# A change to a kernel

A Trainium2 kernel in raw Bass. Each change is traced through the code before it is run; then its result is given, and at the end why.

## The inputs

From the reference program:

~~~python
kernel_name = 'mk_xattn_ffn_d1_seqx_r4_cef4a8'
~~~

The reference program's inputs, by name, type and shape:

~~~text
x: float32 [16, 256, 512]
ctx_2048: float32 [16, 256, 512]
L0_xattn_Wq: float32 [256, 256]
L0_xattn_bq: float32 [256]
L0_xattn_Wk: float32 [256, 256]
L0_xattn_bk: float32 [256]
L0_xattn_Wv: float32 [256, 256]
L0_xattn_bv: float32 [256]
L0_xattn_Wo: float32 [256, 256]
L0_xattn_bo: float32 [256]
L0_ffn_A: float32 [8, 64, 512]
L0_ffn_B: float32 [8, 512, 64]
L0_ffn_Wr: float32 [8, 512]
L0_ffn_br: float32 [8]
~~~

## The kernel

This version passes the check below. Parts that the changes do not touch are left out, as marked.

~~~python
from contextlib import ExitStack
import concourse.bass as bass
from concourse import mybir
F32 = mybir.dt.float32
F32R = mybir.dt.float32r
ALU = mybir.AluOpType
ACT = mybir.ActivationFunctionType
X_AXIS = mybir.AxisListType.X
P = 128
BATCHES, C, T = 16, 256, 512
HEADS, KC = 16, 16
SCALE = float(KC) ** -0.5
E, R, D = 8, 64, 512
EPS = 1e-5
CH = C // P
DCH = D // P
QUADS = HEADS // 4
PIECES = T // P
STEPS = QUADS * PIECES
LAG = 6
UNITS = 4 * STEPS
SPLIT_ROWS = 96
FULL_ROWS = SPLIT_ROWS + 2
NORM = 14
QUAD_NORM = [0, 3, 7, 10]
ROUTE = 10
BLOCKS = T // 32
PADS_BEFORE = [0, 2, 4, 7, 10]
V_ROW = 3 * (KC + 1) + 32
BANK_TURNS = [
# ... lines 31 to 34 left out
FIRST_TILE_OUT = [(1, 1), (2, 0), (2, 1), (2, 3), (3, 0), (3, 1)]
SECOND_TILE_OUT = [(3, 3), (4, 0), (4, 1), (4, 3), (5, 0), (5, 1)]
Q0, K0, V0 = [(5, 3), (6, 0), (6, 1)], [(6, 3), (7, 0), (7, 1)], [(8, 3), (9, 0), (9, 1)]
Q1, K1, V1 = [(7, 3), (8, 0), (8, 1)], [(11, 3), (12, 0), (12, 1)], [(13, 0), (13, 1)]
TURN_MAX = [(4, 1), (8, 1), (12, 1)]
OUT0, OUT1 = [(9, 3), (10, 0), (10, 1)], [(10, 3), (11, 0), (11, 1)]
FIRST_FULL, LAST_FULL = 3, BATCHES - 3
class Iteration:
    def __init__(self, b, looped=False):
        self.b, self.looped = b, looped
    def live(self, offset):
        return self.looped or 0 <= self.b + offset < BATCHES
def counts(n):
    return not isinstance(n, int) or n > 0
def stand_alone(eng, sem):
    eng.sem_inc(sem, 1)
def run_iterations(eng, body):
    for b in range(-1, FIRST_FULL):
        body(Iteration(b))
    with eng.Fori(FIRST_FULL, LAST_FULL + 1) as b:
        body(Iteration(b, looped=True))
    for b in range(LAST_FULL + 1, BATCHES + 2):
        body(Iteration(b))
def xattn_experts(nc, x, ctx_in, wq_t, wk_t, wv_t, wo_t, bq, bk, bv, bo, a_t, b_t, wr_t, br, out):
    with ExitStack() as stack:
        def sb(name, shape, dt=F32):
            return stack.enter_context(nc.sbuf_tensor(name, shape, dt))
        def bank(name):
            return stack.enter_context(nc.psum_tensor(name, [P, 512], F32))
        def sem(name):
            return stack.enter_context(nc.semaphore(name))
        def split(name, shape):
            return sb(f"{name}_hi", shape, F32R), sb(f"{name}_lo", shape, F32R)
# ... lines 68 to 104 left out
        xn2_t_parts = hidden_t_parts = split("turned_rows", [P, CH, DCH, P])
        stats1 = sb("stats1", [P, CH, 6])
        mean_var1 = sb("mean_var1", [P, CH, 2])
        var_eps1 = sb("var_eps1", [P, CH])
        rstd1 = sb("rstd1", [P, CH])
# ... lines 110 to 180 left out
        y_done = sem("y_done")
        stats1_done = sem("stats1_done")
        var1_done = sem("var1_done")
        rstd1_done = sem("rstd1_done")
# ... lines 185 to 191 left out
        def heads_part(part, c):
            return xn_parts[part][:, 1, :] if c else heads0_parts[part][:, :]
        def quad_v(q):
            return v_ones[:, q, :, 0:4 * (KC + 1)].rearrange("p s (i k) -> p s i k", k=KC + 1)
# ... lines 196 to 212 left out
        def _(sp):
            def load_x(b):
                sp.dma_start(xn[:, :, :], x_view[b, :, :, :]).then_inc(x_in, 16)
            def load_ctx(b):
                sp.dma_start(ctx_raw[:, :, :], ctx_view[b, :, :, :]).then_inc(ctx_in_sem, 16)
# ... lines 218 to 227 left out
                def stack_part(to, part, places):
                    for n in places:
                        sp.dma_start(to[16 * n:16 * n + 16, heads, :].bitcast(F32),
                                     part[rows, c, :].bitcast(F32)).then_inc(stack_in[q], 16)
# ... lines 232 to 244 left out
            def stack_max(b, q):
                sp.wait_ge(max_lo_done, b * 4 + (q + 1))
                for n in range(2):
                    row = SPLIT_ROWS + n
                    to = q_stack[row:row + 1, 4 * q:4 * q + 4, :].rearrange("o h (s t) -> o (h s) t", t=P)
                    sp.dma_start(to.bitcast(F32), max_rows[:, n, :].bitcast(F32)).then_inc(max_rows_in[q], 16)
            def store(b, t):
                sp.wait_ge(y_done, b * 2 + (t + 1))
                stand_alone(sp, passed)
                sp.dma_start(out_view[b, :, t, :], y_out[:, t, :]).then_inc(out_stored[t], 16)
# ... lines 255 to 260 left out
            def iteration(it):
# ... lines 262 to 272 left out
                if it.live(-2):
                    store(b - 2, 1)
                if not it.looped and b == 1:
                    sp.wait_ge(weights_lo_done, len(first_splits))
                if it.live(-1):
# ... lines 278 to 296 left out
        def _(pool):
# ... lines 298 to 310 left out
            def set_zeros(to, q):
                nc.gpsimd.memset(to[0:SPLIT_ROWS, 4 * q:4 * q + 4, :].bitcast(F32), 0.0).then_inc(pads_set, 1)
            def set_ones(q):
                nc.gpsimd.memset(k_stack[SPLIT_ROWS:FULL_ROWS, 4 * q:4 * q + 4, :].bitcast(F32),
                                 1.0).then_inc(pads_set, 1)
            def set_pads(q):
                n = PADS_BEFORE[q]
                set_zeros(q_stack, q)
                pool.wait_ge(pads_set, n + 1)
                set_zeros(k_stack, q)
                pool.wait_ge(pads_set, n + 2)
                if q > 1:
                    set_ones(q)
                    pool.wait_ge(pads_set, n + 3)
# ... lines 325 to 327 left out
            def bias_v(b, q):
                pool.wait_ge(v_plain_done, b * 2 + 2)
                if counts(b * STEPS + (4 * q + 4 - STEPS)):
                    pool.wait_ge(pv_done, b * STEPS + (4 * q + 4 - STEPS))
                stand_alone(pool, passed)
                bias = bv_sb[:, 64 * q:64 * q + 64].rearrange("p (i k) -> p i k", k=KC)
                nc.gpsimd.tensor_tensor(
                    quad_v(q)[:, :, :, 0:KC], v_plain[:, :, 64 * q:64 * q + 64].rearrange("p s (i k) -> p s i k", k=KC),
                    bias.unsqueeze(1).to_broadcast([P, PIECES, 4, KC]), ALU.add).then_inc(v_ones_done, 1)
            def low_rest(raw, parts, c, need_sem, need, done):
                pool.wait_ge(need_sem, need)
                stand_alone(pool, passed)
                nc.gpsimd.tensor_tensor(parts[1][:, c, :], raw[:, c, :], parts[0][:, c, :],
                                        ALU.subtract).then_inc(done, 1)
            def heads_low(batch):
                pool.wait_ge(heads_hi_done, batch * 2 + 1)
                stand_alone(pool, passed)
                nc.gpsimd.tensor_tensor(heads_part(1, 0), heads_out[:, :], heads_part(0, 0),
                                        ALU.subtract).then_inc(heads_lo_done[0], 1)
            def split_ctx(batch):
                for c in range(CH):
                    low_rest(ctx_raw, ctx_parts, c, ctx_hi_done, batch * 2 + (c + 1), ctx_lo_done)
            def split_weights(splits, n):
                for (hi, lo), raw in splits:
                    pool.wait_ge(weights_hi_done, n + 1)
                    nc.gpsimd.tensor_tensor(lo[:, :, :], raw, hi[:, :, :], ALU.subtract).then_inc(weights_lo_done, 1)
                    n += 1
            def root(b, stats, mean_var, var_eps, rstd, stats_sem, need, var_sem, var_count, rstd_sem):
                pool.wait_ge(stats_sem, need)
                stand_alone(pool, passed)
                nc.gpsimd.tensor_scalar(var_eps, mean_var, EPS, None, ALU.add).then_inc(var_sem, 1)
                pool.wait_ge(var_sem, var_count)
                nc.gpsimd.tensor_tensor(rstd, var_eps, minus_half[:, 0:rstd.shape[1]],
                                        ALU.pow).then_inc(rstd_sem, 1)
# ... lines 362 to 376 left out
            def root1(batch):
                root(batch, stats1, mean_var1[:, :, 1], var_eps1[:, :], rstd1[:, :], stats1_done,
                     batch * 4 + 4, var1_done, batch + 1, rstd1_done)
            def iteration(it):
                b = it.b
                if not it.looped and b == 0:
                    first_iteration()
                    return
# ... lines 385 to 391 left out
                if it.live(-1):
                    heads_low(b - 1)
                if not it.looped and b == -1:
                    pool.wait_ge(rstd1_done, 1)
                    split_weights(first_splits, 0)
# ... lines 397 to 410 left out
        def _(act):
            def exps(batch, step, i):
                act.wait_ge(s2_ready, batch * UNITS + (4 * step + i + 1))
                if i == 0:
                    if counts(batch * STEPS + (step - 1)):
                        act.wait_ge(pv_done, batch * STEPS + (step - 1))
                nc.scalar.activation(probs[:, step % 2, i, :], s2_bank[i % 2][:, :], ACT.Exp,
                                     scale=SCALE).then_inc(exp_done, 1)
            def high_part(batch, name, hi, bias, chunk, n):
                act.wait_ge(qk_ready, batch * 4 + (n + 1))
                for q in (2 * chunk, 2 * chunk + 1):
                    if counts(batch * 96):
                        act.wait_ge(stack_in[q], batch * 96)
                nc.scalar.activation(hi[:, chunk, :], bank_of[name][:, :], ACT.Identity,
                                     bias=bias[:, chunk:chunk + 1]).then_inc(qk_hi_done, 1)
            def v_out(batch, half):
                act.wait_ge(v_ready, batch * 2 + (half + 1))
                if counts(batch * 4):
                    act.wait_ge(v_ones_done, batch * 4)
                nc.scalar.copy(v_plain[:, 2 * half:2 * half + 2, :].rearrange("p s c -> p (s c)"),
                               bank_of[f"v{half}"][:, :]).then_inc(v_plain_done, 1)
            def max_high(batch, q):
                act.wait_ge(max_turned, batch * 4 + (q + 1))
                if q:
                    act.wait_ge(max_rows_in[q - 1], batch * 32 + 32)
                else:
                    if counts(batch * 32):
                        act.wait_ge(max_rows_in[QUADS - 1], batch * 32)
                nc.scalar.copy(max_rows[:, 0, :], bank_of[f"max{q}"][0:4 * PIECES, 0:P]).then_inc(max_hi_done, 1)
            def x_turn(batch, t):
                act.wait_ge(x_turned, batch * 2 + (t + 1))
                if counts(batch * 2):
                    act.wait_ge(y_ready, batch * 2)
                nc.scalar.copy(xn2_t_parts[0][:, t, :, :].rearrange("p d r -> p (d r)"),
                               bank_of[f"x_turn{t}"][:, :]).then_inc(xn2_t_hi_done, 1)
            def hidden_turn(batch, t):
                act.wait_ge(hidden_turned, batch * 2 + (t + 1))
                act.wait_ge(hidden_ready, batch * 2 + 2)
                nc.scalar.copy(hidden_t_parts[0][:, t, :, :].rearrange("p d r -> p (d r)"),
                               bank_of[f"hidden_turn{t}"][:, :]).then_inc(hidden_t_hi_done, 1)
            def ctx_high(batch, c):
                act.wait_ge(ctx_in_sem, batch * 16 + 16)
                if counts(batch * 2):
                    act.wait_ge(v_ready, batch * 2)
                nc.scalar.copy(ctx_parts[0][:, c, :], ctx_raw[:, c, :]).then_inc(ctx_hi_done, 1)
            def xn_high(batch, c):
                act.wait_ge(xn_done, batch * 2 + (c + 1))
                if counts(batch * 4 - 1):
                    act.wait_ge(qk_ready, batch * 4 - 1)
                if counts(batch * 2 - 4):
                    act.wait_ge(out_ready, batch * 2 - 4)
                nc.scalar.copy(xn_parts[0][:, c, :], xn[:, c, :]).then_inc(xn_hi_done, 1)
            def heads_high(batch, c, last_use):
                act.wait_ge(norm_done, batch * NORM + (QUAD_NORM[2 * c + 1] + 4))
                if counts(batch * 2):
                    act.wait_ge(out_ready, batch * 2)
                if last_use:
                    act.wait_ge(qk_ready, batch * 4 + 11)
                nc.scalar.copy(heads_part(0, c), heads_out[:, :]).then_inc(heads_hi_done, 1)
            def split_weights(splits):
                for (hi, _), raw in splits:
                    nc.scalar.copy(hi[:, :, :], raw).then_inc(weights_hi_done, 1)
            def logits_out(batch):
                act.wait_ge(logits_ready, batch + 1)
                if counts(batch):
                    act.wait_ge(logit_turned, batch)
                nc.scalar.activation(logits_t[:, :], bank_of["logits"][0:E, 0:CH * P], ACT.Identity,
                                     bias=br_sb[:, 0:1]).then_inc(logits_t_done, 1)
            def logit_exp(batch):
                act.wait_ge(route_done, batch * ROUTE + 3)
                nc.scalar.activation(exp_logit[:, :, :], below_top[:, :, :], ACT.Exp).then_inc(exp_logit_done, 1)
            def iteration(it):
                b = it.b
                if not it.looped and b == 0:
                    act.wait_ge(later_weights_in, 16 * len(later_loads))
                    split_weights(later_splits)
                for s in range(STEPS):
                    for i in range(5):
# ... lines 489 to 507 left out
                        if it.live(1):
# ... lines 509 to 522 left out
                            if (s, i) == (13, 3):
                                v_out(b + 1, 1)
                        if not it.looped and b == 0 and (s, i) == (LAG, 0):
                            act.wait_ge(weights_lo_done, len(first_splits) + 3)
                        if i < 4 and s < LAG and it.live(-1):
                            exps(b - 1, s + STEPS - LAG, i)
                        if i < 4 and s >= LAG and it.live(0):
                            exps(b, s - LAG, i)
            act.wait_ge(first_weights_in, 16 * len(first_loads))
            split_weights(first_splits[:1])
            for c in range(CH):
                xn_high(0, c)
            split_weights(first_splits[1:2])
            for c in range(CH):
                ctx_high(0, c)
            split_weights(first_splits[2:])
            run_iterations(act, iteration)
        @block.vector
        def _(dve):
            def set_zeros(to):
                nc.vector.memset(to[0:SPLIT_ROWS, 0:4, :].bitcast(F32), 0.0).then_inc(first_zeros_set, 1)
            def row_max(batch, q, piece, i):
                dve.wait_ge(s1_ready, batch * UNITS + (16 * q + 4 * piece + i + 1))
                nc.vector.tensor_reduce(neg_max[:, q, i, piece:piece + 1], s1_bank[i % 2][:, :], X_AXIS, ALU.max,
                                        negate=True).then_inc(max_done, 1)
            def max_low(batch, q):
                dve.wait_ge(max_hi_done, batch * 4 + (q + 1))
                nc.vector.tensor_tensor(max_rows[:, 1, :], bank_of[f"max{q}"][0:4 * PIECES, 0:P], max_rows[:, 0, :],
                                        ALU.subtract).then_inc(max_lo_done, 1)
            def low_part(batch, name, hi, lo, bias, chunk, n):
                dve.wait_ge(qk_hi_done, batch * 4 + (n + 1))
                nc.vector.scalar_tensor_tensor(
                    out=lo[:, chunk, :], in0=bank_of[name][:, :], scalar=bias[:, chunk:chunk + 1],
                    in1=hi[:, chunk, :], op0=ALU.add, op1=ALU.subtract).then_inc(qk_lo_done, 1)
            def turn_quad(batch, q):
                first = batch * NORM + QUAD_NORM[q]
                if counts(first):
                    dve.wait_ge(norm_done, first)
                dve.wait_ge(pv_done, batch * STEPS + (4 * q + 4))
                nc.vector.transpose(turned[:, :, :].rearrange("p n k -> p (n k)"),
                                    pv_bank[:, :]).then_inc(norm_done, 1)
            def normalise(batch, q):
                first = batch * NORM + QUAD_NORM[q]
                dve.wait_ge(norm_done, first + 1)
                nc.vector.reciprocal(inv_sum[:, :, :], turned[:, :, KC:KC + 1]).then_inc(norm_done, 1)
                dve.wait_ge(norm_done, first + 2)
                half = slice(KC * (q % 2), KC * (q % 2) + KC)
                nc.vector.tensor_tensor(normed[:, :, half], turned[:, :, 0:KC],
                                        inv_sum[:, :, :].to_broadcast([P, BLOCKS, KC]),
                                        ALU.mult).then_inc(norm_done, 1)
            def turn_back(batch, q):
                dve.wait_ge(norm_done, batch * NORM + (QUAD_NORM[q] + 3))
                if q == 3:
                    dve.wait_ge(heads_lo_done[0], batch + 1)
                elif counts(batch):
                    dve.wait_ge(heads_lo_done[1], batch)
                nc.vector.transpose(heads_out[:, :],
                                    normed[:, :, :].rearrange("p n k -> p (n k)")).then_inc(norm_done, 1)
            def heads_low(batch):
                dve.wait_ge(heads_hi_done, batch * 2 + 2)
                nc.vector.tensor_tensor(heads_part(1, 1), heads_out[:, :], heads_part(0, 1),
                                        ALU.subtract).then_inc(heads_lo_done[1], 1)
            def low_rest(raw, parts, c, need_sem, need, done):
                dve.wait_ge(need_sem, need)
                nc.vector.tensor_tensor(parts[1][:, c, :], raw[:, c, :], parts[0][:, c, :],
                                        ALU.subtract).then_inc(done, 1)
            def turned_low(parts, name, t, need_sem, need, done):
                dve.wait_ge(need_sem, need)
                hi, lo = (part[:, t, :, :].rearrange("p d r -> p (d r)") for part in parts)
                nc.vector.tensor_tensor(lo, bank_of[f"{name}{t}"][:, :], hi, ALU.subtract).then_inc(done, 1)
            def statistics(c, source, stats, done):
                nc.vector.bn_stats(stats[:, c, :], source[:, c, :]).then_inc(done, 1)
            def mean_variance(batch, c, stats, mean_var, done):
                dve.wait_ge(done, batch * 4 + (2 * c + 1))
                stand_alone(dve, passed)
                nc.vector.bn_aggr(mean_var[:, c, :], stats[:, c, :]).then_inc(done, 1)
            def scale_rows(c, to, source, mean_var, rstd, done):
                nc.vector.tensor_scalar(to[:, c, :], source[:, c, :], mean_var[:, c, 0:1], rstd[:, c:c + 1],
                                        ALU.subtract, ALU.mult).then_inc(done, 1)
            def statistics1(batch, c):
                dve.wait_ge(x_in, batch * 16 + 16)
                statistics(c, xn, stats1, stats1_done)
            def layernorm1(batch, c):
                dve.wait_ge(rstd1_done, batch + 1)
                scale_rows(c, xn, xn, mean_var1, rstd1, xn_done)
            def residual(batch, c):
                dve.wait_ge(out_ready, batch * 2 + (c + 1))
                dve.wait_ge(x_again_in, batch * 16 + 16)
                nc.vector.scalar_tensor_tensor(
                    out=x2[:, c, :], in0=bank_of[f"out{c}"][:, :], scalar=bo_sb[:, c:c + 1],
                    in1=x2[:, c, :], op0=ALU.add, op1=ALU.add).then_inc(x2_done, 1)
            def statistics2(batch, c):
                dve.wait_ge(x2_done, batch * 2 + (c + 1))
                statistics(c, x2, stats2, stats2_done)
            def layernorm2(batch, c):
                dve.wait_ge(rstd2_done, batch * 2 + (c + 1))
                if counts(batch * 16):
                    dve.wait_ge(out_stored[c], batch * 16)
                scale_rows(c, xn2, x2, mean_var2, rstd2, xn2_done)
            def route_start(batch):
                n = batch * ROUTE
                wide = [P, CH, E]
                dve.wait_ge(logit_turned, batch + 1)
                nc.vector.tensor_copy(logit[:, :, :],
                                      bank_of["logit_turn"][:, 0:CH * E].rearrange("p (t e) -> p t e", t=CH)
                                      ).then_inc(route_done, 1)
                dve.wait_ge(route_done, n + 1)
                nc.vector.tensor_reduce(top[:, :, :], logit[:, :, :], X_AXIS, ALU.max).then_inc(route_done, 1)
                dve.wait_ge(route_done, n + 2)
                nc.vector.tensor_tensor(below_top[:, :, :], logit[:, :, :], top[:, :, :].to_broadcast(wide),
                                        ALU.subtract).then_inc(route_done, 1)
                nc.vector.tensor_tensor(is_top[:, :, :], logit[:, :, :], top[:, :, :].to_broadcast(wide),
                                        ALU.is_equal).then_inc(route_done, 1)
            def route_choice(batch):
                n = batch * ROUTE
                wide = [P, CH, E]
                dve.wait_ge(route_done, n + 4)
                nc.vector.tensor_tensor(top_rank[:, :, :], is_top[:, :, :], rank[:, :, :],
                                        ALU.mult).then_inc(route_done, 1)
                dve.wait_ge(route_done, n + 5)
                nc.vector.tensor_reduce(best_rank[:, :, :], top_rank[:, :, :], X_AXIS,
                                        ALU.max).then_inc(route_done, 1)
                dve.wait_ge(route_done, n + 6)
                nc.vector.tensor_tensor(chosen[:, :, :], top_rank[:, :, :], best_rank[:, :, :].to_broadcast(wide),
                                        ALU.is_equal).then_inc(route_done, 1)
            def route_gate(batch):
                n = batch * ROUTE
                wide = [P, CH, E]
                dve.wait_ge(exp_logit_done, batch + 1)
                nc.vector.tensor_reduce(exp_sum[:, :, :], exp_logit[:, :, :], X_AXIS,
                                        ALU.add).then_inc(route_done, 1)
                dve.wait_ge(route_done, n + 8)
                nc.vector.reciprocal(weight[:, :, :], exp_sum[:, :, :]).then_inc(route_done, 1)
                dve.wait_ge(route_done, n + 9)
                nc.vector.scalar_tensor_tensor(
                    out=gate[:, :, :], in0=chosen[:, :, :], scalar=1.0 / R, in1=weight[:, :, :].to_broadcast(wide),
                    op0=ALU.mult, op1=ALU.mult).then_inc(route_done, 1)
            def gate_hidden(batch, t):
                dve.wait_ge(route_done, batch * ROUTE + ROUTE)
                dve.wait_ge(hidden_ready, batch * 2 + (t + 1))
                nc.vector.tensor_tensor(
                    hidden[:, t, :].rearrange("p (e r) -> p e r", e=E),
                    bank_of[f"hidden{t}"][:, :].rearrange("p (e r) -> p e r", e=E),
                    gate[:, t, :].unsqueeze(2).to_broadcast([P, E, R]), ALU.mult).then_inc(hidden_done, 1)
            def result(batch, t):
                dve.wait_ge(y_ready, batch * 2 + (t + 1))
                nc.vector.tensor_tensor(y_out[:, t, :], bank_of[f"y{t}"][:, :], x2[:, t, :],
                                        ALU.add).then_inc(y_done, 1)
            def iteration(it):
                b = it.b
                if not it.looped and b == 0:
                    dve.wait_ge(later_weights_in, 16 * len(later_loads))
                for s in range(STEPS):
                    for i in range(4):
                        if it.live(0):
                            row_max(b, s // PIECES, s % PIECES, i)
                        if it.live(-2):
                            if (s, i) == (0, 0):
                                route_gate(b - 2)
                            if (s, i) == (0, 1):
                                gate_hidden(b - 2, 0)
                            if (s, i) == (0, 2):
                                gate_hidden(b - 2, 1)
                            if (s, i) in ((1, 1), (3, 0)):
                                turned_low(hidden_t_parts, "hidden_turn", s // 2, hidden_t_hi_done,
                                           b * 2 + (s // 2 - 3), hidden_t_lo_done)
                            if (s, i) in ((4, 0), (6, 0)):
                                result(b - 2, s // 2 - 2)
                        if it.live(-1):
                            if (s, i) in ((2, 3), (6, 3)):
                                turn_quad(b - 1, s // 4 + 2)
                            if (s, i) in ((1, 2), (5, 0), (7, 1)):
                                normalise(b - 1, {1: 1, 5: 2, 7: 3}[s])
                            if (s, i) == (0, 3):
                                max_low(b - 1, 3)
                            if (s, i) in ((2, 0), (8, 1)):
                                turn_back(b - 1, 1 if s == 2 else 3)
                            if (s, i) in ((11, 1), (12, 0)):
                                mean_variance(b - 1, s - 11, stats2, mean_var2, stats2_done)
                            if (s, i) == (9, 2):
                                heads_low(b - 1)
                            if (s, i) in ((10, 2), (11, 2)):
                                residual(b - 1, s - 10)
                            if (s, i) in ((11, 0), (11, 3)):
                                statistics2(b - 1, i // 3)
                            if (s, i) in ((12, 1), (13, 0)):
                                layernorm2(b - 1, s - 12)
                            if (s, i) in ((13, 1), (14, 1)):
                                turned_low(xn2_t_parts, "x_turn", s - 13, xn2_t_hi_done, b * 2 + (s - 14),
                                           xn2_t_lo_done)
                            if (s, i) == (15, 2):
                                route_start(b - 1)
                            if (s, i) == (15, 3):
                                route_choice(b - 1)
                        if it.live(0):
                            if (s, i) in ((4, 3), (8, 3), (12, 2)):
                                max_low(b, s // 4 - 1)
                            if (s, i) in ((10, 3), (14, 3)):
                                turn_quad(b, s // 4 - 2)
                            if (s, i) == (14, 0):
                                normalise(b, 0)
                        if it.live(1) and it.live(0):
                            if (s, i) in ((3, 2), (4, 1)):
                                layernorm1(b + 1, s - 3)
                        if it.live(2):
                            if (s, i) in ((14, 3), (15, 1)):
                                mean_variance(b + 2, s - 14, stats1, mean_var1, stats1_done)
                            if (s, i) in ((14, 2), (15, 0)):
                                statistics1(b + 2, s - 14)
                        if it.live(1):
                            if (s, i) == (7, 0):
                                low_part(b + 1, "q0", q_hi, q_lo, bq_sb, 0, 0)
                            if (s, i) == (7, 3):
                                low_part(b + 1, "k0", k_hi, k_lo, bk_sb, 0, 1)
                            if (s, i) == (9, 0):
                                low_part(b + 1, "q1", q_hi, q_lo, bq_sb, 1, 2)
                            if (s, i) == (13, 2):
                                low_part(b + 1, "k1", k_hi, k_lo, bk_sb, 1, 3)
            set_zeros(q_stack)
            for c in range(CH):
                statistics1(0, c)
                mean_variance(0, c, stats1, mean_var1, stats1_done)
            set_zeros(k_stack)
            for c in range(CH):
                layernorm1(0, c)
            for c in range(CH):
                low_rest(xn, xn_parts, c, xn_hi_done, c + 1, xn_lo_done)
            for c in range(CH):
                low_rest(ctx_raw, ctx_parts, c, ctx_hi_done, c + 1, ctx_lo_done)
            dve.wait_ge(first_weights_in, 16 * len(first_loads))
            dve.wait_ge(ident_set, 6)
            run_iterations(dve, iteration)
        @block.tensor
        def _(pe):
            def scores_for_max(batch, s, i):
                q, head, rows = s // PIECES, 4 * (s // PIECES) + i, slice(P * (s % PIECES), P * (s % PIECES) + P)
                if s % PIECES == 0 and i == 0:
                    pe.wait_ge(stack_in[q], batch * 96 + 96)
                if counts(batch * UNITS + (4 * s + i - 1)):
                    pe.wait_ge(max_done, batch * UNITS + (4 * s + i - 1))
                nc.tensor.matmul(s1_bank[i % 2][:, :], q_stack[0:SPLIT_ROWS, head, rows],
                                 k_stack[0:SPLIT_ROWS, head, :], start=True, stop=True).then_inc(s1_ready, 1)
            def scores_less_max(batch, s, i):
                q, head, rows = s // PIECES, 4 * (s // PIECES) + i, slice(P * (s % PIECES), P * (s % PIECES) + P)
                if s % PIECES == 0 and i == 0:
                    pe.wait_ge(max_rows_in[q], batch * 32 + 32)
                if counts(batch * UNITS + (4 * s + i - 1)):
                    pe.wait_ge(exp_done, batch * UNITS + (4 * s + i - 1))
                nc.tensor.matmul(s2_bank[i % 2][:, :], k_stack[0:FULL_ROWS, head, rows],
                                 q_stack[0:FULL_ROWS, head, :], start=True, stop=True).then_inc(s2_ready, 1)
            def probs_times_v(batch, s):
                q, piece = s // PIECES, s % PIECES
                if piece == 0:
                    pe.wait_ge(v_ones_done, batch * 4 + (q + 1))
                    last = QUAD_NORM[q - 1] if q else QUAD_NORM[QUADS - 1] - NORM
                    if counts(batch * NORM + (last + 1)):
                        pe.wait_ge(norm_done, batch * NORM + (last + 1))
                pe.wait_ge(exp_done, batch * UNITS + (4 * s + 4))
                for i in range(4):
                    v_at = (KC + 1) * i
                    last = nc.tensor.matmul(pv_bank[32 * i:32 * i + 32, :], v_ones[:, q, piece, v_at:v_at + 32],
                                            probs[:, s % 2, i, :], start=piece == 0, stop=piece == PIECES - 1)
                last.then_inc(pv_done, 1)
            def products(chunks):
                return [(part, other, chunk) for part, other in ((0, 0), (0, 1), (1, 0)) for chunk in range(chunks)]
            def project(name, weights, source, c, n):
                part, w_part, kc = products(CH)[n]
                return nc.tensor.matmul(bank_of[name][:, :], weights[w_part][:, kc, P * c:P * c + P],
                                        source[part][:, kc, :], start=n == 0, stop=n == len(products(CH)) - 1)
            def query(it, c, share):
                b = it.b
                if share == 0:
                    if c == 1:
                        pe.wait_ge(qk_lo_done, b * 4 + 5)
                    elif it.live(-2):
                        pe.wait_ge(y_done, b * 2 - 3)
                    elif it.live(0):
                        pe.wait_ge(qk_lo_done, b * 4 + 4)
                    pe.wait_ge(xn_hi_done, b * 2 + 4)
                    if not it.looped and b == -1:
                        pe.wait_ge(weights_lo_done, 1)
                for n in range(2 * share, 2 * share + 2):
                    if n >= 4:
                        pe.wait_ge(xn_lo_done, b * 2 + (n - 1))
                    last = project(f"q{c}", wq_parts, xn_parts, c, n)
                if share == 2:
                    last.then_inc(qk_ready, 1)
            def key(it, c, share):
                b = it.b
                if share == 0:
                    if c == 1:
                        pe.wait_ge(qk_lo_done, b * 4 + 7)
                    elif it.live(-2):
                        pe.wait_ge(y_done, b * 2 - 2)
                    elif it.live(-1):
                        pe.wait_ge(max_lo_done, b * 4)
                    elif it.live(0):
                        pe.wait_ge(v_plain_done, b * 2 + 1)
                    pe.wait_ge(ctx_lo_done, b * 2 + 4)
                    if not it.looped and b == -1:
                        pe.wait_ge(weights_lo_done, 2)
                for n in range(2 * share, 2 * share + 2):
                    last = project(f"k{c}", wk_parts, ctx_parts, c, n)
                if share == 2:
                    last.then_inc(qk_ready, 1)
            def value(it, half, share, shares):
                b = it.b
                if share == 0:
                    if half == 0:
                        pe.wait_ge(qk_lo_done, b * 4 + 6)
                    elif it.live(0):
                        pe.wait_ge(max_lo_done, b * 4 + 3)
                if not it.looped and b == -1:
                    pe.wait_ge(weights_lo_done, 3)
                each = [(n, *product) for n in range(2) for product in products(CH)]
                for m in range(len(each) // shares * share, len(each) // shares * (share + 1)):
                    n, part, w_part, kc = each[m]
                    rows = slice(P * (2 * half + n), P * (2 * half + n) + P)
                    last = nc.tensor.matmul(bank_of[f"v{half}"][:, C * n:C * n + C], ctx_parts[part][:, kc, rows],
                                            wv_parts[w_part][:, kc, :], start=m % 6 == 0, stop=m % 6 == 5)
                if share == shares - 1:
                    last.then_inc(v_ready, 1)
            def output(it, c, share):
                b = it.b
                if share == 0:
                    if c == 0 and it.live(0):
                        pe.wait_ge(max_lo_done, b * 4 + 2)
                    elif c == 1 and it.live(1):
                        pe.wait_ge(v_plain_done, b * 2 + 3)
                    elif c == 1 and it.live(-2):
                        pe.wait_ge(y_done, b * 2 - 2)
                for n in range(2 * share, 2 * share + 2):
                    kc = n // 3
                    part, w_part = ((0, 0), (0, 1), (1, 0))[n % 3]
                    if c == 0 and n % 3 == 0:
                        pe.wait_ge(heads_hi_done, b * 2 + (kc - 1))
                    if c == 0 and n % 3 == 2:
                        pe.wait_ge(heads_lo_done[kc], b)
                    last = nc.tensor.matmul(bank_of[f"out{c}"][:, :], wo_parts[w_part][:, kc, P * c:P * c + P],
                                            heads_part(part, kc), start=n == 0, stop=n == 5)
                if share == 2:
                    last.then_inc(out_ready, 1)
            def turn_max(it, off, q):
                b = it.b
                if q == 3 and it.live(-2):
                    pe.wait_ge(route_done, b * ROUTE + (1 - 2 * ROUTE))
                elif q == 3:
                    pe.wait_ge(v_plain_done, b * 2 + 1)
                elif q == 0 and it.live(-2):
                    pe.wait_ge(hidden_t_lo_done, b * 2 - 2)
                elif q == 0:
                    pe.wait_ge(v_plain_done, b * 2 + 2)
                elif q == 1:
                    pe.wait_ge(max_lo_done, b * 4 + 1)
                elif it.live(-1):
                    pe.wait_ge(x2_done, b * 2 - 1)
                else:
                    pe.wait_ge(max_lo_done, b * 4 + 2)
                pe.wait_ge(max_done, (b + off) * UNITS + (16 * q + 16))
                nc.tensor.matmul(bank_of[f"max{q}"][0:4 * PIECES, 0:P],
                                 neg_max[:, q, :, :].rearrange("p h s -> p (h s)"),
                                 ident[:, :], start=True, stop=True).then_inc(max_turned, 1)
            def turn_x(batch, t):
                if t == 0:
                    pe.wait_ge(x2_done, batch * 2 + 2)
                else:
                    pe.wait_ge(xn2_t_lo_done, batch * 2 + 1)
                pe.wait_ge(xn2_done, batch * 2 + (t + 1))
                for d in range(DCH):
                    last = nc.tensor.transpose(bank_of[f"x_turn{t}"][:, P * d:P * d + P],
                                               xn2[:, t, P * d:P * d + P], ident[:, :])
                last.then_inc(x_turned, 1)
            def router(it, half):
                if half == 0:
                    if it.live(1):
                        pe.wait_ge(qk_lo_done, it.b * 4 + 8)
                    pe.wait_ge(xn2_t_hi_done, it.b * 2)
                else:
                    pe.wait_ge(xn2_t_lo_done, it.b * 2)
                for n in range(6 * half, 6 * half + 6):
                    part, w_part, d = products(DCH)[n]
                    last = nc.tensor.matmul(bank_of["logits"][0:E, 0:CH * P], wr_parts[w_part][:, d, :],
                                            xn2_t_parts[part][:, :, d, :], start=n == 0, stop=n == 11)
                if half == 1:
                    last.then_inc(logits_ready, 1)
            def turn_logits(batch):
                pe.wait_ge(logits_t_done, batch + 1)
                stand_alone(pe, passed)
                for t in range(CH):
                    last = nc.tensor.transpose(bank_of["logit_turn"][:, E * t:E * t + E],
                                               logits_t[:, P * t:P * t + P], ident[0:E, 0:E])
                last.then_inc(logit_turned, 1)
            def expert_in(it, batch, t, unit):
                if unit == 0:
                    if t == 0 and it.live(1):
                        pe.wait_ge(v_plain_done, it.b * 2 + 4)
                    elif t == 0 and it.live(0):
                        pe.wait_ge(max_lo_done, it.b * 4 + 3)
                    pe.wait_ge(xn2_t_hi_done, batch * 2 + (t + 1))
                for n in range(3 * unit, 3 * unit + 3):
                    if n == 2 * DCH:
                        pe.wait_ge(xn2_t_lo_done, batch * 2 + (t + 1))
                    part, a_part, d = products(DCH)[n]
                    last = nc.tensor.matmul(bank_of[f"hidden{t}"][:, :], xn2_t_parts[part][:, t, d, :],
                                            a_parts[a_part][:, d, :], start=n == 0, stop=n == 11)
                if unit == 3:
                    last.then_inc(hidden_ready, 1)
            def turn_hidden(batch, t):
                if t == 1:
                    pe.wait_ge(hidden_t_lo_done, batch * 2 + 1)
                pe.wait_ge(hidden_done, batch * 2 + (t + 1))
                for d in range(DCH):
                    last = nc.tensor.transpose(bank_of[f"hidden_turn{t}"][:, P * d:P * d + P],
                                               hidden[:, t, P * d:P * d + P], ident[:, :])
                last.then_inc(hidden_turned, 1)
# ... lines 938 to 1002 left out
            def iteration(it):
                b = it.b
                if not it.looped and b == 1:
                    pe.wait_ge(weights_lo_done, len(first_splits) + len(later_splits))
                for s in range(STEPS):
# ... lines 1008 to 1023 left out
def kernel(**inputs):
# ... lines 1025 to 1029 left out
    def columns(w):
        return w.reshape(w.shape[0], -1, P).transpose(2, 1, 0)
    def by_quad(w):
        return w.reshape(QUADS, 4, KC, -1).transpose(0, 2, 1, 3).reshape(HEADS * KC, -1)
    def chunks(v):
        return v.reshape(CH, P).transpose(1, 0)
# ... lines 1036 to 1048 left out
    args = [nc.dram_tensor(name, v.shape, mybir.dt.from_np(v.dtype), kind="ExternalInput").ap()
            for name, v in arrays.items()]
    args.append(nc.dram_tensor("out_dram", (BATCHES, C, T), F32, kind="ExternalOutput").ap())
# ... lines 1052 to 1055 left out
~~~

## The check

Each version is built for the chip and then run in the instruction-level simulator with its race detector on. The run must end, and the outputs must be finite and agree with the reference within bounds. A version can fail by a data race, a semaphore race, a deadlock, NaN or inf, wrong values, a read of memory that it has not written, or a refusal by the build. The simulator fills memory that was never written with NaN and refuses most reads of bytes that still belong to an earlier tile. The race detector takes semaphore waits and drains, with what follows from them, as order. Queue order serves between TensorE's matmuls and transposes, except in the row-tile case below; on another engine it does not order a compute instruction's write after an earlier compute instruction's read, whatever the distance. It also counts as data races, when nothing orders them, two engines on one PSUM bank and 32-partition quadrant, reads included; two matmuls from different row tiles of one tiling mode into one bank and quadrant; and two Pool instructions in which different Q7 cores both read or both write the same 16 partitions, the cores being counted from each operand's start partition. A wait on an engine's compute instruction covers its earlier compute instructions. Most reads of SBUF or PSUM bytes last written under another tensor's name are refused, padding included.

## Change 1, to the kernel above

~~~diff
--- before.py
+++ after.py
@@ -724,7 +724,12 @@
                         if it.live(1) and it.live(0):
                             if (s, i) in ((3, 2), (4, 1)):
                                 layernorm1(b + 1, s - 3)
-                        if it.live(2):
+                        if not it.looped and b == 0:
+                            if s < CH and i == 1:
+                                statistics1(1, s)
+                            if s < CH and i == 3:
+                                mean_variance(1, s, stats1, mean_var1, stats1_done)
+                        if it.live(0) and it.live(2):
                             if (s, i) in ((14, 3), (15, 1)):
                                 mean_variance(b + 2, s - 14, stats1, mean_var1, stats1_done)
                             if (s, i) in ((14, 2), (15, 0)):
~~~

### Trace

1. Hunk, `iteration` of the vector block. An added block, `if not it.looped and b == 0`, runs `statistics1(1, s)` at `i == 1` and `mean_variance(1, s, ...)` at `i == 3`, for s = 0 and 1. The steady block's guard becomes `it.live(0) and it.live(2)`. Touched: `xn` (read), `stats1`, `mean_var1`, `stats1_done`, `passed`, `x_in`. No PSUM bank, shape or tensor name is new.

2. Which trips change? At b = -1, `live(2)` held (batch 1) and `live(0)` is false, so four instructions leave the end of that trip. At b = 0 the new block does batch 1, then the steady block does batch 2. At b = 1, 2 and in the loop, 3 to 13, both guards hold; b = 13 serves batch 15. At b = 14 and later, `live(2)` is false. Batch 0 stays in the prelude. Each batch is served once, in order.

3. `stats1_done` counts. The prelude leaves 4. At (0,1) statistics makes 5; at (0,3) the wait is 1*4 + 1 = 5 and aggregation makes 6. At (1,1) statistics makes 7; at (1,3) the wait is 4 + 3 = 7 and aggregation makes 8. Pool's `root1(1)` waits for `batch * 4 + 4` = 8. Batch 2 at (14,2) makes 9 and (14,3) waits for 9. Only DVE instructions increment this semaphore in the printed code, so each value has one meaning.

4. Is `xn` loaded when (0,1) reads it? `dve.wait_ge(x_in, batch * 16 + 16)` asks for 32, the full count of the second load, and it moved with the read. The load lines are left out, but the wait used to stand earlier in DVE's program, so placing it later can only loosen the demand on SP.

5. Could batch 2's load overwrite `xn` while the moved statistics read it? `load_x`'s waits are left out. Its rows must outlast `xn_high(1, c)`, which needs `xn_done`, which comes from `layernorm1(1, c)` at (3,2) and (4,1), later than (1,1). Those uses come after the moved reads, so a guard protecting them also covers the statistics.

6. Does the in-place write follow the statistics' read? `layernorm1(1, 0)` waits for `rstd1_done` at 2; Pool's second root follows `stats1_done` at 8, which covers both statistics and both aggregations. That is a semaphore chain, and DVE's queue order would not do: the check says that it does not order a compute instruction's write after an earlier compute instruction's read.

7. Reuse of the small buffers. `stats1[:, 0, :]` is rewritten at (0,1) after batch 0's aggregation read it; prelude `layernorm1(0, c)` waited for `rstd1_done` at 1, which followed count 4. `mean_var1` is rewritten at (0,3) after `layernorm1(0, c)` read it as a scalar; the wait for 5 names a later DVE instruction and so covers those reads. For batch 2, the (14,3) wait for 9 covers `layernorm1(1, 1)` at (4,1), and Pool's reads were over once `rstd1_done` reached 2. Pool rewrites `rstd1` only after count 8, past batch 0's scaling.

8. Do removed waits matter? Leaving b = -1 removes `x_in` at 32 and `stats1_done` at 5 and 7. DVE's printed b = -1 accesses after that are only the `low_part` calls, with their own `qk_hi_done` waits, then `row_max(0, ...)` with `s1_ready`. None leaned on the removed ones.

9. Can it deadlock? Pool's `root1(1)` now needs DVE to reach (1,3) of trip 0. DVE gets there through `later_weights_in` and `row_max` for units 1 to 8, which need quad 0's stack. Quad 0's zeros are DVE's own `set_zeros` in the prelude, and its projections need `weights_lo_done` 1 to 3, from `split_weights(first_splits, 0)` at b = -1. The exps of batch 0 start at LAG, s = 6.

10. The place of `root1(1)` on Pool is left out (`first_iteration`, `iteration`), as is who issues the later loads. Printed `layernorm1(1, 0)` at (3,2) already needs that root, so Pool work before it cannot wait past (3,2). Only Pool work after the root that DVE needs before (1,3) would close a cycle; no printed line shows any.

11. At (0,1) to (1,3) the neighbours are `row_max` calls writing `neg_max`; the `live(-1)` and `live(-2)` branches are off. No operand is new, so legality is unchanged.

12. Forecast: a pass. The riskiest new access is the late write of `mean_var1` at (0,3) and (1,3) shortly before its readers; `root1`'s wait for 8 and `layernorm1`'s wait for `rstd1_done` close it. The remaining doubt is a deadlock through Pool's unseen order.

Verdict before the run: it passes the check (chance of passing: 85 in 100).

### Result

The version passed the check.

## Why change 1 passed

A near version deadlocked:

~~~text
DeadlockException: Deadlock detected!
simulate(): machine quiescent with 9 timeline(s) still parked — deadlock:
  Core 0: DVE waits for PL, PL waits for DVE.
  The program has branches, so an instruction said to be still to come may never run.
  Core 0: DVE is stuck at I-2639 (TensorScalarPtr, kernel.py:600): rstd1_done (Sem160) is 1 and must be >= 2. PL I-732 (TensorTensor, kernel.py:360) would add 1, but comes 2 instructions after I-729, where PL is stuck; 4 more instructions would add to it.
[cut]
~~~

From that version to this one:

~~~diff
--- before.py
+++ after.py
@@ -726,8 +726,8 @@
                                 layernorm1(b + 1, s - 3)
                         if not it.looped and b == 0:
-                            if s in (1, 3) and i == 1:
-                                statistics1(1, s // 2)
-                            if s in (1, 3) and i == 3:
-                                mean_variance(1, s // 2, stats1, mean_var1, stats1_done)
+                            if s < CH and i == 1:
+                                statistics1(1, s)
+                            if s < CH and i == 3:
+                                mean_variance(1, s, stats1, mean_var1, stats1_done)
                         if it.live(0) and it.live(2):
                             if (s, i) in ((14, 3), (15, 1)):
~~~

The root of batch 1 must finish before batch 1 is scaled, and DVE runs its stream in order. `layernorm1(1, 0)` at (3,2) waits for `rstd1_done` at 2. Pool's `root1(1)` gives that only after `stats1_done` reaches `batch * 4 + 4` = 8, which needs all four DVE increments 5 to 8.

Here `if s < CH and i == 1` and `i == 3` issue them at (0,1), (0,3), (1,1) and (1,3). All four stand ahead of (3,2), so the count reaches 8 before DVE stops to wait.

The near version used `s in (1, 3)`: (1,1), (1,3), (3,1), (3,3). The last aggregation came after the scaling at (3,2). With DVE parked there the count was 7 and Pool could not go on. The message agrees: DVE is stuck with `rstd1_done` 1, needing 2, and the Pool increment is 2 instructions beyond I-729. The message does not name I-729's wait; it is likely `pool.wait_ge(stats_sem, need)` with 8.

The deciding rule, that an instruction behind a parked wait on its own queue cannot meet that wait, follows from the code's order and the message.

On a chip. No chip run of this version is shown, and a pass in the simulator leaves that open.

The trace in hindsight. The forecast was right. Steps 9 and 10 decided it, with step 3's counts: the root needs DVE at (1,3), and `layernorm1` needs the root at (3,2). The trace never set the DVE-queue cycle out as its main risk; step 12 instead ranked a write of `mean_var1` first.

Step 8 is false: "accesses after that are only the `low_part` calls". At b = -1 those calls stand at (7,0), (7,3), (9,0) and (13,2), before the removed places (14,2) to (15,1); no printed DVE access of that trip follows them. Its conclusion still holds.

Steps 4, 5 and 10 rested on left-out lines; the pass settles their doubts on SP's load and Pool's order in the simulator.

To carry over. When statistics that feed another engine's root are moved within an iteration, place every producing instruction, up to the last count the root waits for, ahead of the first instruction on the same queue that waits for the root's result.
